# A change to a kernel

A Trainium2 kernel in raw Bass. Each change is traced through the code before it is run; then its result is given, and at the end why.

## The inputs

From the reference program:

~~~python
kernel_name = 'mk_xattn_ffn_d2_seqx_r8_4af030'
~~~

The reference program's inputs, by name, type and shape:

~~~text
x: float32 [64, 128, 128]
ctx_1024: float32 [64, 77, 128]
mask_BxS2_bk0: bool [64, 77]
L0_xattn_ln_x_w: float32 [128]
L0_xattn_ln_x_b: float32 [128]
L0_xattn_ln_l_w: float32 [128]
L0_xattn_ln_l_b: float32 [128]
L0_xattn_Wq: float32 [128, 512]
L0_xattn_Wkv: float32 [128, 1024]
L0_xattn_q_scale: float32 [64]
L0_xattn_k_scale: float32 [64]
L0_xattn_Wo: float32 [512, 128]
L0_xattn_ln_o_w: float32 [128]
L0_xattn_ln_o_b: float32 [128]
L0_ffn_weight_q: int8 [128, 128]
L0_ffn_weight_scale: float32 [128]
L0_ffn_bias: float32 [128]
L1_xattn_We: float32 [128, 128]
L1_xattn_W2: float32 [128, 128]
L1_ffn_Wr: float32 [8, 128]
L1_ffn_br: float32 [8]
L1_ffn_W1: float32 [8, 512, 128]
L1_ffn_b1: float32 [8, 512]
L1_ffn_W2: float32 [8, 128, 512]
L1_ffn_b2: float32 [8, 128]
~~~

## The kernel

This version passes the check below. Parts that the changes do not touch are left out, as marked.

~~~python
import math
from contextlib import ExitStack
import concourse.bass as bass
from concourse import mybir
F32 = mybir.dt.float32
F32R = mybir.dt.float32r
BF16 = mybir.dt.bfloat16
I32 = mybir.dt.int32
U32 = mybir.dt.uint32
I8 = mybir.dt.int8
U8 = mybir.dt.uint8
ALU = mybir.AluOpType
ACT = mybir.ActivationFunctionType
AX = mybir.AxisListType.X
P = 128
# ... lines 16 to 26 left out
G = 4
LOOP_FROM, LOOP_TURNS = 18, 10
AHEAD = 3
FILL = 20000
DEEP = 6
EARLY = 12
# ... lines 33 to 35 left out
def whole(nc, x_res, ctx_res, ident, w1_all, w2_all, table, sent, padded, sorted_rows, out, x, ctx, mask,
                     ln_x_w, ln_x_b, ln_l_w, ln_l_b, Wq, Wkv, q_scale, k_scale, Wo, ln_o_w, ln_o_b,
                     weight_q, weight_scale, bias, We, W2, Wr, br, F1, b1, F2, b2):
    B, S, D = x.shape
# ... lines 40 to 43 left out
    PAIRS = H // 2
    E, F = F1.shape[0], F1.shape[1]
    C = F // P
    XW = x_res.shape[2]
    PART = part_rows(B)
    NG = B // G
    assert S == P and D == P and INNER == PAIRS * P and 2 * DH == P and H == E and F == INNER
    with ExitStack() as stack:
        def sb(name, shape, dt=F32):
            return stack.enter_context(nc.sbuf_tensor(name, shape, dt))
        def sem(name):
            return stack.enter_context(nc.semaphore(name))
        fill = sb("fill", [P, 1, D + 3])
# ... lines 57 to 82 left out
        rstd = sb("rstd", [P, 2, 32])
# ... lines 84 to 155 left out
        before = sb("before", [P, E], BF16)
# ... lines 157 to 162 left out
        T, NA = table["iota_f"].shape[1], table["texp"].shape[1]
        W1C, W2C, TOK = F + C, F + D, B * P
        out_rows = out.rearrange("b s d -> (b s) d")
        texp_i, trow_i = table["texp_i"], table["trow_i"]
# ... lines 167 to 174 left out
        ps = stack.enter_context(nc.psum_tensor("ps", [P, 8, 512], F32))
# ... lines 176 to 197 left out
        setup_p = sem("setup_p")
# ... lines 199 to 209 left out
        rs_ready = sem("rs_ready")
# ... lines 211 to 240 left out
        names = ("setup_d", "setup_t", "setup_c", "routed", "b_in", "wT_done", "w_copied", "w_taken", "tot_done", "tot_copied",
# ... lines 242 to 245 left out
                 "sc_done", "nmax_done", "pr_done", "sinv_done", "vs_done", "out_done", "x3_done",
                 "cc_done", "tc_done", "tcT_done", "tc_copied", "cols_done", "lg_done", "lg_copied",
# ... lines 248 to 254 stand in the diff
        N_W, N_LATE = 7 * 16, 3 * 16
        SECOND = 7
        SETUP_V, SETUP_G, FIRST_G = 12, 10, 9
        SETUP_P = 10
        LAST = B + 10
        def rounds(run, eng):
            for j in range(-1, LOOP_FROM):
                run(j, j % 2, (j - 2) % 4, (j - 2) // 4 - 1)
            with eng.Fori(0, LOOP_TURNS) as turn:
                for n in range(4):
                    run(LOOP_FROM + 4 * turn + n, n % 2, n, (LOOP_FROM - 2) // 4 - 1 + turn, True)
# ... lines 266 to 270 left out
        def has(b, inside):
            return inside or 0 <= b < B
        def group(g, inside):
            return inside or 0 <= g < NG
        CHAINS = {B + 4: B + 7, B + 5: B + 8, B + 8: B + 9}
        def chained(j, inside):
            return inside or j <= B + 2 or j in CHAINS
        def chain(j, inside):
            if inside or j <= B + 2:
                return j + 4
            return max([B + 6] + [n for at, n in CHAINS.items() if at <= j])
        def after(eng, name, g, inside):
            if inside or g >= 0:
                eng.wait_ge(s[name], g + 1)
        def grp(res, g, w=slice(0, D)):
            return res[:, bass.ds(G * g, G), w]
# ... lines 287 to 293 stand in the diff
            return PLACES * (j - TAIL) + place - 1
        REST = range(PLACES * (LAST + 1 - TAIL) - 1, NA + 1)
        SECOND_PART = range(NA - 2, T + 1)
        def has_tile(k, part):
            return (0, NA)[part] <= k < (NA, T)[part]
        def past(eng, name, k):
            if k >= 0:
                eng.wait_ge(se[name], k + 1)
# ... lines 302 to 305 left out
        def _(sp):
            def ask(n):
                lot = lots[n]
                sp.dma_start(x_res[:, lot, 0:D], x[lot].rearrange("b s d -> s b d")).then_inc(ld_lot[n], 16)
                sp.wait_ge(ctx_zeroed, n + 1)
                sp.dma_start(ctx_res[0:M, lot, :], ctx[lot].rearrange("b m d -> m b d")).then_inc(ld_lot[n], 16)
            def arrived(n):
                sp.wait_ge(ld_lot[n], 32)
                sp.sem_inc(tokens_in, lots[n].stop - lots[n].start)
            def expert(e):
                sp.dma_start(w1_all[:, e, 0:F].rearrange("p (c d) -> p c d", d=D),
                             F1[e].rearrange("(c p) d -> p c d", p=P)).then_inc(ld_exp[e], 16)
                sp.dma_start(w2_all[:, e, 0:F], F2[e]).then_inc(ld_exp[e], 16)
            ask(0)
            for col, v in enumerate((ln_l_w, ln_l_b, ln_x_w, ln_x_b)):
                sp.dma_start(ln_cols[:, col:col + 1], v.rearrange("(p a) -> p a", a=1)).then_inc(ld_ln, 16)
            arrived(0)
            ask(1)
            sp.dma_start(qs_b[:, :], q_scale.partition_broadcast(P)).then_inc(ld_w, 16)
            sp.dma_start(ks_b[:, :], k_scale.partition_broadcast(P)).then_inc(ld_w, 16)
            sp.dma_start(mask_raw[0:B, 0:M], mask).then_inc(ld_w, 16)
# ... lines 327 to 329 left out
            sp.dma_start(lno_w[:, :], ln_o_w.partition_broadcast(P)).then_inc(ld_late, 16)
            sp.dma_start(lno_b[:, :], ln_o_b.partition_broadcast(P)).then_inc(ld_late, 16)
            for to, src in ((wq_raw[:, :], weight_q), (we_raw, We), (w2_raw, W2),
# ... lines 333 to 336 left out
                sp.dma_start(to, src, allow_slow_non_contiguous=True).then_inc(second_in, 16)
# ... lines 338 to 344 left out
            sp.wait_ge(setup_v, SETUP_V)
            sp.dma_start(sorted_rows[sorted_rows.shape[0] - E * P:, :].rearrange("(t p) w -> p t w", p=P),
                         fill[:, :, :].to_broadcast([P, E, D + 3])).then_inc(fill_out, 16)
            for e in range(E):
                sp.dma_start(w1_all[:, e, F:F + C], b1[e].rearrange("(c p) -> p c", p=P),
                             allow_slow_non_contiguous=True).then_inc(s["b_in"], 16)
                sp.dma_start(w2_all[:, e, F:F + D], b2[e].partition_broadcast(P)).then_inc(s["b_in"], 16)
            sp.wait_ge(fill_out, 16)
            sp.wait_ge(s["b_in"], 16 * 2 * E)
            def load(k):
# ... lines 355 to 379 stand in the diff
            for n in range(4):
                sp.wait_ge(se[f"out_sent{n}"], 16 * len(range(n, T, 4)))
        @block.scalar
        def _(act):
# ... lines 384 to 386 left out
            for col, v in enumerate((q_scale, k_scale)):
                for half in (0, 1):
# ... lines 389 to 402 stand in the diff
                    last.then_inc(se["relu_done"], 1)
            def first_weights():
                for n, bank, w in first_flips():
                    if n > 1:
                        act.wait_ge(s["wT_done"], n + 1)
                        nc.scalar.activation(w, ps[:, bank, :], ACT.Copy).then_inc(s["w_copied"], 1)
            def run(j, par, rho, g, inside=False):
# ... lines 410 to 426 left out
                if has(j, inside):
                    for kt in (0, 1):
                        act.wait_ge(v_done, 2 * j + kt + 1)
                        nc.scalar.activation(v_sb[:, par, kt, :, 0:DH], ps_v[kt].rearrange("p (h d) -> p h d", d=DH),
# ... lines 431 to 444 left out
                if not inside and 0 <= j < E - AHEAD:
                    act.wait_ge(s["wT_done"], 2 * (j + AHEAD) + 1)
                    nc.scalar.activation(w1_all[:, j + AHEAD, 0:F], ps[:, 7, :], ACT.Copy).then_inc(s["w_copied"], 1)
                    act.wait_ge(s["wT_done"], 2 * (j + AHEAD) + 2)
                    nc.scalar.activation(w2_all[:, j + AHEAD, 0:F], ps[:, 3, :], ACT.Copy).then_inc(s["w_copied"], 1)
# ... lines 450 to 459 left out
                if rho == 3 and group(g, inside):
                    after(act, "ke_done", g, inside)
                    nc.scalar.activation(ke_t[:, :, :], ps[:, 7, 0:G * M].rearrange("p (g m) -> p g m", m=M),
                                         ACT.Copy).then_inc(s["ke_copied"], 1)
                def roots():
                    if chained(j, inside):
                        act.wait_ge(var_ready, chain(j, inside))
                        if has(j + 1, inside):
                            act.wait_ge(ss_done, j + 2)
                        nc.scalar.activation(rs_ln[:, :], var_in[:, :], ACT.Ln,
                                             scale=float(2 ** LN_LIFT)).then_inc(ln_done, 1)
                        act.wait_ge(ln_done, chain(j, inside))
                        nc.scalar.activation(rs_y0[:, :], rs_ln[:, :], ACT.Exp, scale=-0.5,
# ... lines 473 to 479 stand in the diff
                if rho == 2 and group(g, inside):
                    after(act, "qT_done", g, inside)
# ... lines 482 to 485 left out
                def exps(units):
                    for n in units:
                        act.wait_ge(sim_done, 4 * j + n + 1)
                        nc.scalar.activation(prob[:, n // 2, n % 2 * INNER:(n % 2 + 1) * INNER], ps_s[n], ACT.Exp,
                                             bias=(mask_now[:, par:par + 1] if n > 1 else
                                                   neg_shift[:, 0:1])).then_inc(exp_done, 1)
                def scaled_tokens():
                    if has(j + 2, inside):
# ... lines 494 to 496 left out
                        for n, rows in enumerate((P, M)):
                            last = nc.scalar.activation(xc_t[:, par, n, 0:rows], ps_xc[:, n * P:n * P + rows], ACT.Identity,
                                                        scale=ln_cols[:, 2 * n:2 * n + 1], bias=ln_cols[:, 2 * n + 1:2 * n + 2])
                        last.then_inc(xct_sb, 1)
# ... lines 501 to 506 stand in the diff
                if not inside and j == -1:
                    first_weights()
# ... lines 509 to 518 left out
            run(-3, 1, 3, -3)
            act.wait_ge(ld_ln, 4 * 16)
            run(-2, 0, 0, -2)
# ... lines 522 to 528 stand in the diff
            nc.gpsimd.memset(ctx_res[:, lots[0], :], 0.0).then_inc(ctx_zeroed, 1)
            nc.gpsimd.memset(mask_f[:, :], 0.0).then_inc(setup_p, 1)
            nc.gpsimd.memset(ident[:, :], 0.0).then_inc(setup_p, 1)
            nc.gpsimd.memset(var_in[:, :], 1.0).then_inc(setup_p, 1)
            nc.gpsimd.memset(fill[:, :, 0:D + 2], 0.0).then_inc(setup_p, 1)
            nc.gpsimd.memset(fill[:, :, D + 2:D + 3].bitcast(I32), FILL).then_inc(setup_p, 1)
            nc.gpsimd.iota(ids[:, :], pattern=[[P, B]], base=0, channel_multiplier=1).then_inc(setup_p, 1)
            pool.wait_ge(setup_p, 6)
            nc.gpsimd.affine_select(out=ident[:, :], in_=ident[:, :], compare_op=ALU.not_equal, fill=1.0,
# ... lines 538 to 548 left out
            def store(k, part):
                if has_tile(k - 1, part):
                    past(pool, "fin", k - 1)
                    n = (k - 1) % 4
                    nc.gpsimd.indirect_dma_start(
                        out=out_rows,
                        out_offset=bass.IndirectOffsetOnAxis(ap=rows[:, k - 1, D + 2:D + 3].bitcast(U32), axis=0),
                        in_=o_now[:, n, :], in_offset=None, bounds_check=TOK - 1,
                        oob_is_err=False).then_inc(se[f"out_sent{n}"], 16)
            def scatter(g, lanes, inside):
                after(pool, "staged", g, inside)
                pool.sem_inc(s["stage_seen"], 1)
                for i in lanes:
                    nc.gpsimd.indirect_dma_start(
                        out=sorted_rows, out_offset=bass.IndirectOffsetOnAxis(ap=idx[:, i:i + 1], axis=0),
                        in_=stage[:, i, :], in_offset=None).then_inc(sent[i // 2], 16)
            def run(j, par, rho, g, inside=False):
# ... lines 566 to 568 left out
                if rho == 2 and group(g, inside):
                    after(pool, "x2_done", g - 1, inside)
                    pool.wait_ge(x1_done, G * (g + 1))
                    nc.gpsimd.tensor_tensor(xb[:, :, :], grp(x_res, g),
                                            bias_b[:, :].unsqueeze(1).to_broadcast([P, G, D]),
# ... lines 574 to 591 stand in the diff
                        if has(j, inside):
                            pool.wait_ge(v_done, 2 * j + 2)
                        pool.sem_inc(xct_seen, 1)
                        nc.gpsimd.tensor_copy(xc_hi[:, par, :, :], xc_t[:, par, :, :]).then_inc(hi_done, 1)
                        pool.wait_ge(hi_done, j + 3)
                        nc.gpsimd.tensor_tensor(xc_lo[:, par, :, :], xc_t[:, par, :, :],
                                                xc_hi[:, par, :, :].bitcast(F32), ALU.subtract).then_inc(lo_done, 1)
                if not inside and j == -2:
                    high_low()
                if has(j + 3, inside):
                    pool.wait_ge(xc_mv, j + 4)
                    nc.gpsimd.tensor_tensor(var_tmp[:, :], xc_stat[:, 1 - par, :, 1], var_mul[:, :],
# ... lines 604 to 606 left out
                if has(j - 2, inside):
                    pool.wait_ge(o_mv, j - 1)
                    last = nc.gpsimd.tensor_tensor(var_in[:, 26:27], o_stat[:, par, 1:2], var_add[:, 2:3], ALU.add)
                for at, name, stat, of, n in ((0, "a_mv", stat_a, g, G), (3, "b_mv", stat_b, g, 1),
                                              (2, "c_mv", stat_c, g - 1, 1)):
                    if rho == at and group(of, inside):
                        pool.wait_ge(s[name], n * (of + 1))
                        last = nc.gpsimd.tensor_tensor(var_in[:, 28:28 + G], stat[:, :, 1], var_add[:, 3:3 + G], ALU.add)
                if chained(j, inside):
                    n = chain(j, inside)
# ... lines 617 to 625 left out
                    nc.gpsimd.tensor_tensor(rstd[:, par, :], rs_t4[:, :], rs_t3[:, :], ALU.mult).then_inc(rs_ready, 1)
                if inside or j != -2:
                    high_low()
                if has(j, inside):
                    if inside or j > 1:
                        pool.wait_ge(x1_done, j - 1)
                    nc.gpsimd.tensor_tensor(x_b[:, par, :], one(x_res, j), lno_b[:, :], ALU.add).then_inc(xb_done, 1)
                if not inside and j == -1:
# ... lines 634 to 642 stand in the diff
                        scatter(g - 2, (2, 3), inside)
                if not inside and 0 <= j < len(lots) - 3:
                    nc.gpsimd.memset(ctx_res[:, lots[j + 3], :], 0.0).then_inc(ctx_zeroed, 1)
# ... lines 646 to 649 left out
            nc.gpsimd.memset(upper_f, 1.0).then_inc(setup_p, 1)
            nc.gpsimd.iota(rev_i[:, :], pattern=[[-1, E]], base=E, channel_multiplier=0).then_inc(setup_p, 1)
            nc.gpsimd.iota(part_i[:, :], pattern=[[PART, E]], base=0, channel_multiplier=0).then_inc(setup_p, 1)
# ... lines 653 to 660 stand in the diff
            nc.gpsimd.affine_select(out=upper_f, in_=upper_f, compare_op=ALU.is_gt, fill=0.0,
                                    base=0, pattern=[[1, P]], channel_multiplier=-1).then_inc(setup_p, 1)
            rounds(run, pool)
            for k in REST:
                store(k, 0)
            for k in SECOND_PART:
# ... lines 667 to 678 stand in the diff
                    past(dve, "relu_done", k - 2)
                    nc.vector.tensor_copy(w1_now[n], flat(w1_all[:, bass.ds(e, 1), :])).then_inc(se["w1_set"], 1)
                    past(dve, "fin", k - 2)
                    nc.vector.tensor_tensor(xb2[:, n, :], row[:, 0:D], flat(w2_all[:, bass.ds(e, 1), F:W2C]),
                                            ALU.add).then_inc(se["xb_set"], 1)
            def finish(k, part):
                if has_tile(k - 1, part):
                    n = (k - 1) % 4
                    if k > 4:
                        dve.wait_ge(se[f"out_sent{n}"], 16 * ((k - 1) // 4))
                    if k == 1:
                        dve.wait_ge(onT_done, B)
                    past(dve, "xb_set", k - 1)
                    past(dve, "y_done", k - 1)
                    nc.vector.tensor_tensor(o_now[:, n, :], ps_y[(k - 1) % 2], xb2[:, n, :], ALU.add).then_inc(se["fin"], 1)
# ... lines 694 to 698 left out
            tend, nt, nta, skip_a = table["tend"], table["ntile"], table["ntile_a"], table["skip_a"]
            def whole_tiles(dst, part):
                step(nc.vector.tensor_scalar(dst, table["total"][:, :], 1.0 / P, part, ALU.mult, ALU.add))
# ... lines 702 to 711 left out
            def tiles_ended(end, skip, n):
                wide, ended = [P, n, E], table["ended"][:, 0:n, :]
                step(nc.vector.tensor_tensor(ended, table["iota_f"][:, 0:n].unsqueeze(2).to_broadcast(wide),
                                             end.unsqueeze(1).to_broadcast(wide), ALU.is_ge))
                step(nc.vector.reduce_sum(table["texp"][:, 0:n], ended, AX))
                return ended, skip.unsqueeze(1).to_broadcast(wide)
            def tiles_listed(ended, skip, lo, n, start, scale):
                step(nc.vector.tensor_tensor(ended, ended, skip, ALU.mult))
                step(nc.vector.reduce_sum(table["trow"][:, 0:n], ended, AX))
# ... lines 721 to 732 stand in the diff
                if j == TOTAL_AT + 1:
                    end = running_sum(nta[:, :])
                    step(nc.vector.tensor_scalar(table["end_a"][:, :], end, float(NA), None, ALU.min))
                    step(nc.vector.tensor_copy(nta[:, 0:1], table["end_a"][:, 0:1]))
                    step(nc.vector.tensor_tensor(nta[:, 1:E], table["end_a"][:, 1:E], table["end_a"][:, 0:E - 1],
                                                 ALU.subtract))
                    step(nc.vector.tensor_scalar(skip_a[:, :], nta[:, :], -float(P), float(PART), ALU.mult, ALU.add))
                if j == TOTAL_AT + 2:
                    step(nc.vector.tensor_copy(table["jump"][:, E - 1:E], skip_a[:, E - 1:E]))
                    step(nc.vector.scalar_tensor_tensor(table["jump"][:, 0:E - 1], nta[:, 1:E], float(P), skip_a[:, 0:E - 1],
                                                        ALU.mult, ALU.add))
                    step(nc.vector.tensor_scalar(table["row_b"][:, :], table["iota_f"][:, 0:T - NA], nta[:, 0:1], float(P),
                                                 ALU.add, ALU.mult))
                    tiles_ended(table["end_a"][:, :], skip_a[:, :], NA)
                if j == TOTAL_AT + 3:
                    wide = [P, NA, E]
                    tiles_listed(table["ended"][:, :, :], skip_a[:, :].unsqueeze(1).to_broadcast(wide), 0, NA,
# ... lines 750 to 759 stand in the diff
            def last_table(piece):
                if piece == 0:
                    whole_tiles(nt[:, :], (P - 1.0) / P - 0.5 + 0.5 / P)
                    step(nc.vector.tensor_tensor(nt[:, :], nt[:, :], nta[:, :], ALU.subtract))
                if piece == 1:
                    last_end.append(running_sum(nt[:, :]))
                if piece == 2:
                    step(nc.vector.scalar_tensor_tensor(table["skip"][:, :], nt[:, :], -float(P), table["jump"][:, :],
                                                        ALU.mult, ALU.add))
                    tiles_ended(last_end[0], table["skip"][:, :], T - NA)
                if piece == 3:
                    tiles_listed(table["ended"][:, 0:T - NA, :],
                                 table["skip"][:, :].unsqueeze(1).to_broadcast([P, T - NA, E]), NA, T - NA,
                                 table["row_b"][:, :], 1.0)
                    assert n_r[0] == TABLE_R
            def window(j, par, rho, g, inside):
                last_stat = 1 - par
                if rho == 0:
                    if group(g - 2, inside):
                        after(dve, "lg_done", g - 2, inside)
                        bias_all = br_b[:, :].unsqueeze(1).to_broadcast([P, G, E])
# ... lines 781 to 785 left out
                        nc.vector.tensor_tensor(cand[:, :, :], lg[:, :, :], lmax[:, :].unsqueeze(2).to_broadcast([P, G, E]),
# ... lines 787 to 796 left out
                    if group(g - 1, inside):
                        dve.wait_ge(rs_ready, chain(j - 1, inside))
# ... lines 799 to 802 left out
                if rho == 1:
# ... lines 804 to 806 left out
                    if group(g, inside):
                        dve.wait_ge(rs_ready, chain(j - 1, inside))
# ... lines 809 to 822 left out
                if rho == 2:
# ... lines 824 to 832 left out
                    if group(g - 1, inside):
# ... lines 834 to 839 left out
                        dve.sem_inc(s["c_seen"], 1)
# ... lines 841 to 843 left out
                if rho == 3:
                    if group(g, inside):
# ... lines 846 to 854 left out
                        dve.sem_inc(s["x2_seen"], 1)
# ... lines 856 to 859 left out
                        dve.sem_inc(s["b_seen"], 1)
# ... lines 861 to 863 left out
            def later(j, par, rho, g, inside):
                last_stat = 1 - par
                if rho == 0 and group(g - 2, inside):
# ... lines 867 to 876 left out
                    nc.vector.tensor_tensor(before[:, :], before[:, :], gsum[:, :],
                                            ALU.add).then_inc(s["before_done"], 1)
# ... lines 879 to 891 left out
                if rho == 3 and group(g - 1, inside):
                    dve.wait_ge(rs_ready, chain(j - 1, inside))
                    nc.vector.tensor_copy(grp(x_res, g - 1, slice(D, D + 1)), stat_c[:, :, 0:1])
                    nc.vector.tensor_copy(grp(x_res, g - 1, slice(D + 1, D + 2)),
                                          rstd[:, last_stat, 28:28 + G].unsqueeze(2)).then_inc(s["cols_done"], 1)
# ... lines 897 to 912 left out
            def scales():
                dve.wait_ge(ld_w, N_W)
                nc.vector.tensor_copy(mask_f[0:B, 0:M], mask_raw[0:B, 0:M]).then_inc(setup_v, 1)
# ... lines 916 to 934 left out
            def first_weights():
                for n, bank, w in first_flips():
                    if n < 2:
                        dve.wait_ge(s["wT_done"], n + 1)
                        nc.vector.tensor_copy(w, ps[:, bank, :]).then_inc(s["w_taken"], 1)
            def run(j, par, rho, g, inside=False):
# ... lines 941 to 953 left out
                if has(j - 2, inside):
                    nc.vector.bn_aggr(o_stat[:, par, :], o6[:, :]).then_inc(o_mv, 1)
                    dve.wait_ge(o_mv, j - 1)
                    nc.vector.scalar_tensor_tensor(o_c[:, par, :], ps_o, o_stat[:, par, 0:1],
# ... lines 958 to 960 left out
                if has(j + 3, inside):
                    for n in (0, 1):
                        last = nc.vector.bn_aggr(xc_stat[:, 1 - par, n, :], bn6[:, n, :])
                    last.then_inc(xc_mv, 1)
                if has(j - 3, inside) and rho != 1:
                    if not has(j - 2, inside):
                        dve.wait_ge(s["a_bn"], j - 2)
# ... lines 968 to 984 stand in the diff
                if has(j + 1, inside):
                    for n in range(3):
# ... lines 987 to 991 left out
                    nc.vector.tensor_scalar(var_in[:, 0:3 * H], sumsq[:, :], L2_EPS * L2_EPS, None,
                                            ALU.max).then_inc(ss_done, 1)
# ... lines 994 to 1000 stand in the diff
                    nc.vector.reciprocal(rden[:, :, :], ps_pv[:, :, :, DH]).then_inc(rl_done, 1)
                    dve.wait_ge(rl_done, j)
                    nc.vector.tensor_tensor(o_n[:, :].rearrange("p (b h d) -> p b h d", b=2, d=DH), ps_pv[:, :, :, 0:DH],
                                            rden[:, :, :].unsqueeze(3).to_broadcast(four), ALU.mult).then_inc(on_done, 1)
# ... lines 1005 to 1010 left out
                if has(j + 1, inside) or has(j + 3, inside) or has(j - 2, inside):
                    dve.wait_ge(rs_ready, j + 4)
                if has(j + 1, inside):
                    for n in range(3):
                        nc.vector.tensor_tensor(qk_hat[:, n * INNER:(n + 1) * INNER].rearrange("p (h d) -> p h d", d=DH),
                                                ps_qk[:, n, :].rearrange("p (h d) -> p h d", d=DH),
                                                rstd[:, par, n * H:(n + 1) * H].unsqueeze(2).to_broadcast([P, H, DH]),
                                                ALU.mult).then_inc(scaled, 1)
                if has(j + 3, inside):
                    for n, res in enumerate((x_res, ctx_res)):
                        last = nc.vector.tensor_scalar(xc_hat[:, 1 - par, n, :], one(res, j + 3),
                                                       xc_stat[:, 1 - par, n, 0:1], rstd[:, par, 24 + n:25 + n],
                                                       ALU.subtract, ALU.mult)
                    last.then_inc(hat_ready, 1)
                if has(j - 2, inside):
                    dve.wait_ge(o_cent, j - 1)
                    dve.wait_ge(xb_done, j - 1)
                    nc.vector.scalar_tensor_tensor(one(x_res, j - 2), o_c[:, par, :], rstd[:, par, 26:27], x_b[:, par, :],
                                                   ALU.mult, ALU.add).then_inc(x1_done, 1)
                if not tail(j, inside):
                    send(j, rho, g, inside)
                if not inside and TOTAL_AT <= j < TAIL:
                    first_table(j)
                if tail(j, inside):
                    finish(tile_no(j, 2), 0)
            dve.wait_ge(setup_p, 6)
            dve.sem_inc(setup_v, 1)
# ... lines 1038 to 1044 stand in the diff
                nc.vector.tensor_copy(part_f[:, :], part_i[:, :])
                dve.wait_ge(second_in, 16 * SECOND)
                nc.vector.tensor_copy(wq_f, wq_raw[:, :]).then_inc(s["setup_d"], 1)
            def run_and_setup(j, par, rho, g, inside=False):
                run(j, par, rho, g, inside)
                if not inside and j == -1:
                    dve.wait_ge(ld_late, N_LATE)
# ... lines 1052 to 1064 stand in the diff
            def product(dst, tok_hi, tok_lo, w):
                nc.tensor.matmul(dst, tok_hi, w_hi[:, w:w + INNER], start=True, stop=False)
                nc.tensor.matmul(dst, tok_hi, w_lo[:, w:w + INNER], start=False, stop=False)
# ... lines 1068 to 1073 left out
            def flip(bank, raw):
                for c in range(C):
                    last = nc.tensor.transpose(ps[:, bank, c * P:(c + 1) * P], raw[:, c * P:(c + 1) * P], ident[:, :])
# ... lines 1077 to 1129 left out
            def slot_c(j, rho, g, inside):
# ... lines 1131 to 1134 left out
                if rho == 0 and group(g - 2, inside):
# ... lines 1136 to 1138 left out
                    for i in range(G - 1):
                        nc.tensor.matmul(g_small[:, (i + 1) * E:], ones_pp[:, :],
                                         onehot[:, i:i + 1, :].to_broadcast([P, G - 1 - i, E]), start=False, stop=False)
                    nc.tensor.matmul(g_small, ones_pp[:, :], before[:, :].unsqueeze(1).to_broadcast([P, G, E]),
# ... lines 1143 to 1156 left out
                if rho == 3 and group(g - 1, inside):
                    after(pe, "tc_done", g - 1, inside)
                    if group(g, inside):
                        after(pe, "ya_done", g, inside)
                    for i in range(G):
# ... lines 1162 to 1167 stand in the diff
                                     (3, "ya_done", g), (3, "tc_copied", g - 1)):
                    if rho == at and group(of, inside):
                        after(pe, name, of, inside)
            def seven_emptied(j, rho, g, inside):
                if not inside and 0 <= j < E - AHEAD:
                    pe.wait_ge(s["w_copied"], 4 + 2 * j + 1)
                for at, name, of in ((0, "tb_copied", g - 1), (1, "vs_done", g - 1), (2, "ctx_copied", g),
                                     (3, "ke_copied", g)):
                    if rho == at and group(of, inside):
                        after(pe, name, of, inside)
            def tile(k, part):
                if has_tile(k - 1, part):
                    e = pe.value_load(texp_i[0:1, k - 1:k], min_val=0, max_val=E - 1)
                if has_tile(k + 1, part):
                    past(pe, "t_set", k + 1)
                    if k == 0:
                        pe.wait_ge(exp_done, 4 * B)
                    nc.tensor.transpose(ps_t[(k + 1) % 2], t_now[:, (k + 1) % 4, :], ident[:, :]).then_inc(se["T_done"], 1)
                if has_tile(k, part):
                    past(pe, "t_copied", k)
                    past(pe, "w1_set", k)
                    for c in range(C):
                        last = nc.tensor.matmul(ps_h[k % 2][:, c * P:(c + 1) * P], w1_now[k % 4][:, c * P:(c + 1) * P],
                                                t_t[:, k % 4, :], start=True, stop=True)
                    last.then_inc(se["h_done"], 1)
                if has_tile(k - 1, part):
                    past(pe, "relu_done", k - 1)
                    past(pe, "fin", k - 3)
                    for c in range(C):
                        last = nc.tensor.matmul(ps_y[(k - 1) % 2], h_t[:, (k - 1) % 2, c, :],
                                                flat(w2_all[:, bass.ds(e, 1), c * P:(c + 1) * P]), start=c == 0, stop=c == C - 1)
                    last.then_inc(se["y_done"], 1)
            def count():
                nc.tensor.matmul(ps[:, 3, 0:E], ones_pp[:, :], before[:, :], start=True, stop=True).then_inc(s["tot_done"], 1)
            def run(j, par, rho, g, inside=False):
# ... lines 1203 to 1214 left out
                if has(j, inside):
                    if inside or j > 0:
                        pe.wait_ge(exp_done, 4 * j)
                    for kt in (0, 1):
                        last = product(ps_v[kt], xc_hi[:, par, kt, :], xc_lo[:, par, kt, :], 2 * INNER)
                        last.then_inc(v_done, 1)
                slot_b(j, rho, g, inside)
                if tail(j, inside):
                    tile(tile_no(j, 1), 0)
                def weighted(heads):
                    for h in heads:
                        dst = ps[:, 3 if h < H // 2 else 4, h % (H // 2) * VW:(h % (H // 2) + 1) * VW]
                        at = (h % 2 * PAIRS + h // 2) * P
                        for kt in (0, 1):
                            for half in (0, DH):
                                last = nc.tensor.matmul(dst[half:half + DH, :], prob[:, kt, at + half:at + half + DH],
                                                        v_sb[:, 1 - par, kt, h, :], start=kt == 0, stop=kt == 1)
                    return last
                if has(j + 1, inside):
                    pe.wait_ge(lo_done, j + 2)
                    for n, (src, w) in enumerate(((0, 0), (0, INNER), (1, INNER))):
# ... lines 1236 to 1240 left out
                        last = product(ps_qk[:, n, :], xc_hi[:, 1 - par, src, :], xc_lo[:, 1 - par, src, :], w)
                        last.then_inc(qk_done, 1)
                slot_c(j, rho, g, inside)
# ... lines 1244 to 1254 stand in the diff
                if has(j - 1, inside):
                    weighted(range(H // 2)).then_inc(pv_done, 1)
# ... lines 1257 to 1271 left out
                if has(j + 2, inside):
# ... lines 1273 to 1275 left out
                    for n, rows in enumerate((P, M)):
                        last = nc.tensor.transpose(ps_xc[:, n * P:n * P + rows], xc_hat[0:rows, par, n, :],
# ... lines 1278 to 1302 left out
            def run_and_setup(j, par, rho, g, inside=False):
                run(j, par, rho, g, inside)
                if not inside and j == -1:
# ... lines 1306 to 1312 left out
                    nc.tensor.transpose(ps[:, 5, 0:P], mask_f[:, :], ident[:, :]).then_inc(s_maskT, 1)
            rounds(run_and_setup, pe)
            after(pe, "before_done", NG - 1, False)
            count()
            for k in REST:
                tile(k, 0)
            for k in SECOND_PART:
                tile(k, 1)
def part_rows(B):
    return B * P + P
def layers(nc, x, ctx, mask, ln_x_w, ln_x_b, ln_l_w, ln_l_b, Wq, Wkv, q_scale, k_scale, Wo, ln_o_w, ln_o_b,
           weight_q, weight_scale, bias, We, W2, Wr, br, F1, b1, F2, b2, out):
    B, S, D = x.shape
    M = ctx.shape[1]
    E = Wr.shape[0]
    mask = mask.bitcast(U8).rearrange("(b m) -> b m", m=M)
    weight_q = weight_q.bitcast(I8).rearrange("(o i) -> o i", i=D)
    tiles = B * S // P + E - 1
    first = EARLY * G * S // P - (E - 1)
    sorted_rows = nc.dram_tensor("sorted_rows", (E * part_rows(B) + E * P, D + 3), F32, kind="Internal").ap()
    F = F1.shape[1]
    with ExitStack() as stack:
        def sb(name, shape):
            return stack.enter_context(nc.sbuf_tensor(name, shape, F32))
        ident = sb("ident", [P, P])
# ... lines 1338 to 1345 stand in the diff
        sent = [stack.enter_context(nc.semaphore(f"sent{n}")) for n in range(2)]
        padded = stack.enter_context(nc.semaphore("padded"))
        x_res = stack.enter_context(nc.sbuf_tensor("x_res", [P, tiles, D + 3], F32))
        ctx_res = stack.enter_context(nc.sbuf_tensor("ctx_res", [P, B, D], F32))
        whole(nc, x_res, ctx_res, ident, w1_all, w2_all, table, sent, padded, sorted_rows, out, x, ctx, mask,
# ... lines 1351 to 1372 left out
~~~

## The check

Each version is built for the chip and then run in the instruction-level simulator with its race detector on. The run must end, and the outputs must be finite and agree with the reference within bounds. A version can fail by a data race, a semaphore race, a deadlock, NaN or inf, wrong values, a read of memory that it has not written, or a refusal by the build. The simulator fills memory that was never written with NaN and refuses most reads of bytes that still belong to an earlier tile. The race detector takes semaphore waits and drains, with what follows from them, as order. Queue order serves between TensorE's matmuls and transposes, except in the row-tile case below; on another engine it does not order a compute instruction's write after an earlier compute instruction's read, whatever the distance. It also counts as data races, when nothing orders them, two engines on one PSUM bank and 32-partition quadrant, reads included; two matmuls from different row tiles of one tiling mode into one bank and quadrant; and two Pool instructions in which different Q7 cores both read or both write the same 16 partitions, the cores being counted from each operand's start partition. A wait on an engine's compute instruction covers its earlier compute instructions. Most reads of SBUF or PSUM bytes last written under another tensor's name are refused, padding included.

## Change 1, to the kernel above

~~~diff
--- before.py
+++ after.py
@@ -248,7 +248,7 @@
                  "lmax_done", "ge_done", "cand_done", "cmax_done", "oh_done", "rank_done", "place_done", "gsum_done",
                  "own_done", "before_done", "slot_done", "staged")
         s = {n: sem("m_" + n) for n in names}
-        tile_names = ("rows_in", "w1_set", "t_set", "T_done", "t_copied", "h_done", "relu_done", "y_done", "xb_set", "fin",
+        tile_names = ("w1_set", "t_set", "T_done", "t_copied", "h_done", "relu_done", "y_done", "xb_set", "fin",
                       "out_sent0", "out_sent1", "out_sent2", "out_sent3")
         se = {n: sem("e_" + n) for n in tile_names}
         ld = [sem(f"e_ld{n}") for n in range(DEEP)]
@@ -287,7 +287,7 @@
         def one(res, b):
             return res[:, bass.ds(b, 1), 0:D].rearrange("p a d -> p (a d)")
         TAIL, PLACES = B, 3
-        TOTAL_AT = 4 * (EARLY + 2) + 3
+        TOTAL_AT, PAD_AT = 4 * (EARLY + 2) + 3, 4 * (NG + 1) + 3
         def tail(j, inside):
             return not inside and j >= TAIL
         def tile_no(j, place):
@@ -355,25 +355,22 @@
                 row = sp.value_load(trow_i[0:1, k:k + 1], min_val=0, max_val=E * PART + (E - 1) * P)
                 sp.dma_start(rows[:, k, :], sorted_rows[bass.ds(row, P), :]).then_inc(ld[k % DEEP], 16)
             def load_part(lo, hi):
-                for k in range(lo, lo + DEEP):
-                    if k >= 2 * DEEP and k - DEEP < lo:
+                for k in range(lo, hi):
+                    if k >= DEEP:
                         sp.wait_ge(ld[k % DEEP], 16 * (k // DEEP))
                     load(k)
-                for k in range(lo, hi):
-                    sp.wait_ge(ld[k % DEEP], 16 * (k // DEEP + 1))
-                    sp.sem_inc(se["rows_in"], 1)
-                    if k + DEEP < hi:
-                        load(k + DEEP)
             sp.wait_ge(s["routed"], FIRST_R)
             for half in (0, 1):
                 sp.wait_ge(sent[half], 32 * EARLY)
             load_part(0, NA)
             sp.wait_ge(s["routed"], PAD_R)
             for e in range(E):
-                row = sp.value_load(table["pad_i"][0:1, e:e + 1], min_val=0, max_val=(E - 1) * PART + B * P)
-                sp.dma_start(sorted_rows[bass.ds(row, P), :], table["fill"][:, :]).then_inc(padded, 16)
+                row = sp.value_load(table["pad_i"][0:1, e:e + 1], min_val=0, max_val=(E - 1) * PART + (B - G) * P)
+                sp.dma_start(sorted_rows[bass.ds(row, (G + 1) * P), :].rearrange("(t p) w -> p t w", p=P),
+                             fill[:, :, :].to_broadcast([P, G + 1, D + 3])).then_inc(padded, 16)
+                if e > 0:
+                    sp.wait_ge(padded, 16 * e)
             sp.wait_ge(s["routed"], TABLE_R)
-            sp.wait_ge(padded, 16 * E)
             for half in (0, 1):
                 sp.wait_ge(sent[half], 8 * B)
             load_part(NA, T)
@@ -389,14 +386,14 @@
                     act.dma_start(scale_col[half * DH:(half + 1) * DH, col:col + 1],
                                   v.rearrange("(p a) -> p a", a=1)).then_inc(ld_w, 16)
             act.dma_start(wo_sb[:, :, :], Wo.rearrange("(t p) d -> p t d", p=P)).then_inc(ld_late, 16)
-            def tile(k, part):
-                if has_tile(k + 1, part):
-                    past(act, "T_done", k + 1)
+            def tile(k, part, four=0, inside=False):
+                if inside or has_tile(k + 1, part):
+                    past(act, "T_done", k + 4 * four + 1)
                     if k == -1:
                         act.wait_ge(lo_done, B)
                     nc.scalar.activation(t_t[:, (k + 1) % 4, :], ps_t[(k + 1) % 2], ACT.Copy).then_inc(se["t_copied"], 1)
-                if has_tile(k, part):
-                    past(act, "h_done", k)
+                if inside or has_tile(k, part):
+                    past(act, "h_done", k + 4 * four)
                     for c in range(C):
                         last = nc.scalar.activation(h_t[:, k % 2, c, :], ps_h[k % 2][:, c * P:(c + 1) * P], ACT.Relu,
                                                     bias=w1_now[k % 4][:, F + c:F + c + 1])
@@ -473,7 +470,6 @@
                                              bias=lift_bias[:, 0:1]).then_inc(y0_done, 1)
                 if tail(j, inside):
                     tile(tile_no(j, 1), 0)
-                    roots()
                 if rho == 0 and group(g - 1, inside):
                     after(act, "tbT_done", g - 1, inside)
                     nc.scalar.activation(tb_t[:, :, :], g_seven, ACT.Copy).then_inc(s["tb_copied"], 1)
@@ -501,6 +497,8 @@
                 if not inside and j == -2:
                     scaled_tokens()
                 if tail(j, inside):
+                    roots()
+                if tail(j, inside):
                     tile(tile_no(j, 2), 0)
                 else:
                     roots()
@@ -522,7 +520,13 @@
             rounds(run, act)
             for k in REST:
                 tile(k, 0)
-            for k in SECOND_PART:
+            at, turns = NA, (T - 1 - NA) // 4
+            for k in range(NA - 2, at):
+                tile(k, 1)
+            with act.Fori(0, turns) as turn:
+                for n in range(4):
+                    tile(at + n, 1, turn, True)
+            for k in range(at + 4 * turns, T + 1):
                 tile(k, 1)
         @block.gpsimd
         def _(pool):
@@ -574,18 +578,18 @@
                                             ALU.add).then_inc(s["xb2_done"], 1)
                 if rho in (1, 2) and (inside or 0 <= g - 2 < NG - 1):
                     scatter(g - 2, (2 * rho - 2, 2 * rho - 1), inside)
-                if rho == 3 and group(g - 1, inside):
+                def centred(j, g):
                     after(pool, "tcT_done", g - 2, inside)
                     after(pool, "x3_done", g - 1, inside)
-                    pool.wait_ge(rs_ready, chain(j - 1, inside))
+                    pool.wait_ge(rs_ready, chain(j, inside))
                     nc.gpsimd.tensor_tensor(t_c[:, :, :], grp(x_res, g - 1),
                                             stat_c[:, :, 0:1].to_broadcast([P, G, D]), ALU.subtract).then_inc(s["cc_done"], 1)
                     after(pool, "cc_done", g - 1, inside)
                     nc.gpsimd.tensor_tensor(t_c[:, :, :], t_c[:, :, :],
-                                            rstd[:, 1 - par, 28:28 + G].unsqueeze(2).to_broadcast([P, G, D]),
+                                            rstd[:, j % 2 if tail(j, inside) else 1 - par, 28:28 + G].unsqueeze(2).to_broadcast([P, G, D]),
                                             ALU.mult).then_inc(s["tc_done"], 1)
-                if tail(j, inside):
-                    store(tile_no(j, 0), 0)
+                if rho == 3 and group(g - 1, inside) and not tail(j, inside):
+                    centred(j - 1, g)
                 def high_low():
                     if has(j + 2, inside):
                         pool.wait_ge(xct_sb, j + 3)
@@ -634,9 +638,13 @@
                     pool.wait_ge(setup_v, SETUP_V)
                 if has(j + 1, inside):
                     nc.gpsimd.tensor_copy(mask_now[:, 1 - par:2 - par], mask_bias[:, bass.ds(j + 1, 1)]).then_inc(mask_set, 1)
+                if rho == 2 and tail(j, inside) and group(g - 1, inside):
+                    centred(j, g)
                 if tail(j, inside):
+                    store(tile_no(j, 0), 0)
                     store(tile_no(j, 1), 0)
                     if g - 2 == NG - 1 and rho == 0:
+                        pool.wait_ge(padded, 16 * E)
                         scatter(g - 2, (0, 1), inside)
                     store(tile_no(j, 2), 0)
                     if g - 2 == NG - 1 and rho == 0:
@@ -653,8 +661,6 @@
             nc.gpsimd.iota(table["iota_i"][:, :], pattern=[[1, table["iota_i"].shape[1]]], base=0,
                            channel_multiplier=0).then_inc(setup_p, 1)
             nc.gpsimd.iota(table["base_i"][:, :], pattern=[[PART, E]], base=0, channel_multiplier=0).then_inc(setup_p, 1)
-            nc.gpsimd.memset(table["fill"][:, 0:D + 2], 0.0).then_inc(setup_p, 1)
-            nc.gpsimd.memset(table["fill"][:, D + 2:D + 3].bitcast(I32), FILL).then_inc(setup_p, 1)
             nc.gpsimd.memset(before[:, :], 0.0).then_inc(setup_p, 1)
             nc.gpsimd.memset(ones_pp[:, :], 1.0).then_inc(setup_p, 1)
             pool.wait_ge(setup_p, 7)
@@ -667,12 +673,15 @@
                 store(k, 1)
         @block.vector
         def _(dve):
+            number = {}
+            def look_up(k, part):
+                if has_tile(k + 2, part):
+                    number[k + 2] = dve.value_load(texp_i[0:1, k + 2:k + 3], min_val=0, max_val=E - 1)
             def prep(k, part):
                 if has_tile(k + 2, part):
-                    n = (k + 2) % 4
-                    e = dve.value_load(texp_i[0:1, k + 2:k + 3], min_val=0, max_val=E - 1)
+                    n, e = (k + 2) % 4, number[k + 2]
                     past(dve, "T_done", k - 2)
-                    past(dve, "rows_in", k + 2)
+                    dve.wait_ge(ld[(k + 2) % DEEP], 16 * ((k + 2) // DEEP + 1))
                     row = rows[:, k + 2, :]
                     nc.vector.tensor_scalar(t_now[:, n, :], row[:, 0:D], row[:, D:D + 1], row[:, D + 1:D + 2],
                                             ALU.subtract, ALU.mult).then_inc(se["t_set"], 1)
@@ -721,12 +730,12 @@
                 step(nc.vector.tensor_scalar(texp_i[:, lo:lo + n], table["texp"][:, 0:n], float(E - 1), None, ALU.min))
                 step(nc.vector.scalar_tensor_tensor(trow_i[:, lo:lo + n], start, scale, table["trow"][:, 0:n],
                                                     ALU.mult, ALU.add))
-            def first_total():
-                dve.wait_ge(s["tot_done"], 1)
+            def copy_total(n):
+                dve.wait_ge(s["tot_done"], n)
                 nc.vector.tensor_copy(table["total"][:, :], ps[:, 3, 0:E]).then_inc(s["tot_copied"], 1)
+                dve.wait_ge(s["tot_copied"], n)
             def first_table(j):
                 if j == TOTAL_AT:
-                    dve.wait_ge(s["tot_copied"], 1)
                     step(nc.vector.tensor_copy(table["iota_f"][:, :], table["iota_i"][:, 0:T]))
                     step(nc.vector.tensor_copy(table["base_f"][:, :], table["base_i"][:, :]))
                     whole_tiles(nta[:, :], 0.5 / P - 0.5)
@@ -750,10 +759,7 @@
                                  table["iota_f"][:, 0:NA], float(P))
                     assert n_r[0] == FIRST_R
             last_end = []
-            def last_total():
-                dve.wait_ge(s["tot_done"], 2)
-                nc.vector.tensor_copy(table["total"][:, :], ps[:, 3, 0:E]).then_inc(s["tot_copied"], 1)
-                dve.wait_ge(s["tot_copied"], 2)
+            def pad_starts():
                 step(nc.vector.tensor_tensor(table["pad_f"][:, :], table["base_f"][:, :], table["total"][:, :], ALU.add))
                 step(nc.vector.tensor_copy(table["pad_i"][:, :], table["pad_f"][:, :]))
                 assert n_r[0] == PAD_R
@@ -968,17 +974,22 @@
                     nc.vector.bn_aggr(stat_a[:, (rho + 3) % 4, :], bn_a[:, :]).then_inc(s["a_mv"], 1)
                 if tail(j, inside):
                     if j == TAIL:
+                        look_up(-2, 0)
+                        look_up(-1, 0)
                         dve.wait_ge(sim_done, 4 * B)
                         prep(-2, 0)
                     prep(tile_no(j, 0), 0)
+                    look_up(tile_no(j, 1), 0)
                 window(j, par, rho, g, inside)
                 if tail(j, inside):
                     finish(tile_no(j, 0), 0)
                     prep(tile_no(j, 1), 0)
+                    look_up(tile_no(j, 2), 0)
                     if rho != 0:
                         later(j, par, rho, g, inside)
                     finish(tile_no(j, 1), 0)
                     prep(tile_no(j, 2), 0)
+                    look_up(tile_no(j + 1, 0), 0)
                     if rho == 0:
                         later(j, par, rho, g, inside)
                         send(j, rho, g, inside)
@@ -994,7 +1005,10 @@
                 if not tail(j, inside):
                     later(j, par, rho, g, inside)
                 if not inside and j == TOTAL_AT:
-                    first_total()
+                    copy_total(1)
+                if not inside and j == PAD_AT:
+                    copy_total(2)
+                    pad_starts()
                 if has(j - 1, inside):
                     dve.wait_ge(pv_done, j)
                     four = [P, 2, H // 2, DH]
@@ -1038,7 +1052,7 @@
             run(-3, 1, 3, -3)
             run(-2, 0, 0, -2)
             def setup_second():
-                dve.wait_ge(setup_p, 16)
+                dve.wait_ge(setup_p, 14)
                 nc.vector.tensor_copy(ident_bf[:, :], ident[:, :])
                 nc.vector.tensor_copy(upper[:, :], upper_f)
                 nc.vector.tensor_copy(rev_f[:, :], rev_i[:, :])
@@ -1052,13 +1066,18 @@
                     bias_of_mask()
                     setup_second()
             rounds(run_and_setup, dve)
-            last_total()
+            copy_total(3)
             for k in REST:
                 prep(k, 0)
-                last_table(k - REST[0])
+                look_up(k + 1, 0)
+                if k < REST[2]:
+                    for piece in (0, 1):
+                        last_table(2 * (k - REST[0]) + piece)
                 finish(k, 0)
+            look_up(SECOND_PART[0], 1)
             for k in SECOND_PART:
                 prep(k, 1)
+                look_up(k + 1, 1)
                 finish(k, 1)
         @block.tensor
         def _(pe):
@@ -1162,6 +1181,8 @@
                         last = nc.tensor.transpose(g_three[:, i, :], t_c[:, i, :], ident[:, :])
                     last.then_inc(s["tcT_done"], 1)
             def three_emptied(j, rho, g, inside):
+                if not inside and j in (TOTAL_AT, PAD_AT):
+                    pe.wait_ge(s["tot_copied"], 1 if j == TOTAL_AT else 2)
                 if not inside and 0 <= j < E - AHEAD:
                     pe.wait_ge(s["w_copied"], 4 + 2 * j + 2)
                 for at, name, of in ((0, "place_done", g - 2), (1, "pr_done", g - 1), (2, "qt_copied", g),
@@ -1244,11 +1265,10 @@
                 if has(j - 1, inside):
                     pe.wait_ge(exp_done, 4 * j)
                     weighted(range(H // 2, H))
-                if not inside and j == TOTAL_AT:
+                if not inside and j in (TOTAL_AT, PAD_AT):
                     after(pe, "pr_done", g - 1, inside)
-                    after(pe, "before_done", EARLY - 1, inside)
+                    after(pe, "before_done", g - 2, inside)
                     count()
-                    pe.wait_ge(s["tot_copied"], 1)
                 if tail(j, inside):
                     tile(tile_no(j, 2), 0)
                 three_emptied(j, rho, g, inside)
@@ -1338,8 +1358,7 @@
         w1_all = sb("w1_all", [P, E, F + F // P])
         w2_all = sb("w2_all", [P, E, F + D])
         shapes = dict(total=[E], iota_f=[tiles], base_f=[E], ntile=[E], ntile_a=[E], tend=[2, E], end_a=[E], skip=[E],
-                      skip_a=[E], jump=[E], pad_f=[E], row_b=[tiles - first], ended=[first, E], texp=[first], trow=[first],
-                      fill=[D + 3])
+                      skip_a=[E], jump=[E], pad_f=[E], row_b=[tiles - first], ended=[first, E], texp=[first], trow=[first])
         table = {name: sb("table_" + name, [P] + shape) for name, shape in shapes.items()}
         for name, size in (("iota_i", tiles + tiles % 2), ("base_i", E), ("pad_i", E), ("texp_i", tiles), ("trow_i", tiles)):
             table[name] = stack.enter_context(nc.sbuf_tensor("table_" + name, [P, size], I32))
~~~

### Trace

1. Hunks in order:
- `rows_in` is dropped and `PAD_AT` added.
- SP's `load_part` waits on `ld` only. Pads become `(G + 1) * P` rows from `fill`, with a wait on `padded` inside the loop. The full `padded` wait leaves SP.
- ACT `tile` gains `four, inside`, `roots()` moves later in the tail, and the second part runs in `Fori`.
- Pool gets `centred`, moved stores and `wait_ge(padded, 16 * E)`. Two memsets of `table["fill"]` go.
- DVE gets `look_up`, a direct `ld` wait, `copy_total`, `pad_starts`, 16 to 14 on `setup_p`, and two table pieces per trip.
- PE counts at both points, with the `tot_copied` wait moved into `three_emptied`. `table["fill"]` is gone.

2. Row loads. Does one `ld` semaphore carry two loads? Load k first does `sp.wait_ge(ld[k % DEEP], 16 * (k // DEEP))`. Load 0 has no wait, load 6 waits ld[0] >= 16, and load 12 waits 32. DVE waits `16 * ((k + 2) // DEEP + 1)`, which is 16 for row 0 and 32 for row 6. Load 6 starts only after load 0 posted all 16, so each threshold belongs to one DMA. With B = 64 and E = 8 taken as an example, NA = 41 and T = 71; load 41 waits ld[5] >= 96, met by load 35. This closes.

3. Pad geometry. At `PAD_AT` = B + 7, j - 2 = 4NG + 5, so rho = 1, g = NG and g - 2 = NG - 2. `after(pe, "before_done", g - 2, inside)` makes the count cover all groups but the last. That group adds at most 4P rows to an expert, and its last tile rounds up by less than P, so 5P rows suffice. The largest start is (B - 4)P in the expert and ends at (B + 1)P = PART. There is no overlap with the next expert. Scatters in flight from groups up to NG - 2 write below the total. The source broadcast has the form already used for the initial fill.

4. Who orders pads before the last scatter and the second loads? Pool waits `padded, 16 * E` at j = B + 10 before `scatter(g - 2, (0, 1), inside)`. SP then waits `sent[half]` >= 8B, which includes those scatters. The removed SP wait is covered through Pool.

5. The wait inside the pad loop. The lines are `sp.dma_start(...).then_inc(padded, 16)` and then `if e > 0: sp.wait_ge(padded, 16 * e)`. By hand:
- e = 0: issued, no wait.
- e = 1: issued, then wait >= 16, with pads 0 and 1 both possibly in flight.
- e = 4: issued, then wait >= 64. Nothing proved pad 3 complete beforehand, so two or more may be in flight.
- e = 7: issued, then wait >= 112, again with pad 7 outstanding.

Can different increments meet the wait? The Trainium skill's DMA page says a DMA posts its 16 as up to sixteen separate engine completions, that two in-flight DMAs sharing a semaphore let the later one's early completions fill the count of the earlier, and that completion is not FIFO per issuing engine. So >= 16 at e = 1 can be met by some increments of pad 0 and some of pad 1. No line between the two issues waits. Data is unaffected, because Pool's 128 covers all eight, but the intermediate wait is ambiguous.

6. Is this pattern already tolerated elsewhere? `ld_lot`, `fill_out` and `b_in` are waited at full totals. `out_sent{n}` is split by slot. For `sent` at 32 * EARLY, the lines gating restaging are left out. No printed wait is a partial threshold with two plainly unordered DMAs, so the loop in step 5 stands as new.

7. Totals. `copy_total(1)`, `(2)` and `(3)` match three counts. PE places `three_emptied` after tile place 2 at `PAD_AT`. Does DVE need that tile before copying? Its `finish` at place 1 needs `y_done` from PE's tile at place 1, before the count. There is no cycle. The old final count also ran into tiles with no copy wait, so the tile banks are separate from bank 3.

8. Pieces and lookups. REST starts at 32. k = 32 runs pieces 0, 1 and k = 33 runs 2, 3. `number` is filled for 0 and 1 at TAIL, then one ahead; `look_up(SECOND_PART[0], 1)` supplies row NA. This closes.

9. `setup_p`: six early increments plus upper, two iotas, two table iotas, before, ones and affine give 14. This matches.

10. `centred`. At tail rho = 2 it reads `rstd[:, j % 2, ...]`, the plane just written. The old read one turn later used `1 - par`, the same plane. `rs_ready` is waited with `chain(j)`. Could Pool's rewrite at j + 2 race its read? Pool's waits on its own later root steps cover earlier ones; the root steps are partly left out.

11. ACT loop. In the example, turns = 29 // 4 = 7, k runs 41 to 68, then 69 to 71 follow. Modulo 4 and 2 indices repeat over four. `past` evaluates `if k >= 0` on an expression of `turn`, where other helpers guard with `inside`. Whether the builder accepts that comparison is not printed, and no verdict rests on it.

12. Moved `roots()`: it still follows tile place 1 and precedes place 2, the position it has outside the tail relative to the flips. `var_ready` from Pool comes before Pool's stores, so no cycle appears.

13. Weighing. Geometry, totals and lookups close. The `padded` wait is met first among the established faults: from e = 1 it admits increments of two unordered DMAs on every schedule that reaches it. The loop-expression comparison is a lesser risk of refusal. The forecast is a semaphore race on `padded`.

Verdict before the run: it fails with a semaphore race (chance of passing: 33 in 100).

### Result

The version failed with a semaphore race.

~~~text
SemaphoreRace: SP (I-782) waits for semaphore $102 padded >= 16, which can be met by SP (I-765) (incremented it to 16) and also by SP (I-779) (incremented it to 32): on hardware the wait may pass after either.
~~~

## Trying a fix

Step 5 found it: I-765 and I-779 fit pads 0 and 1, and I-782 fits the wait at e = 1 for `padded` >= 16. A repair needs each partial wait ahead of the next pad's issue. No other printed wait shows the slip.

~~~diff
--- before.py
+++ after.py
@@ -367,8 +367,8 @@
             for e in range(E):
                 row = sp.value_load(table["pad_i"][0:1, e:e + 1], min_val=0, max_val=(E - 1) * PART + (B - G) * P)
+                if e > 0:
+                    sp.wait_ge(padded, 16 * e)
                 sp.dma_start(sorted_rows[bass.ds(row, (G + 1) * P), :].rearrange("(t p) w -> p t w", p=P),
                              fill[:, :, :].to_broadcast([P, G + 1, D + 3])).then_inc(padded, 16)
-                if e > 0:
-                    sp.wait_ge(padded, 16 * e)
             sp.wait_ge(s["routed"], TABLE_R)
             for half in (0, 1):
~~~

Before pad e is issued, only pads 0 to e - 1 can have added to `padded`, so 16 * e is their full total and every later increment is ordered after the wait. Pool's 16 * E still covers the last pad before the final scatter. The count is unchanged and SP waits on nothing but its own DMAs, so no cycle arises. The remaining risk is a fault that the first one hid, in `centred`, the second count or the ACT loop. Chance of passing: 79 in 100.

The patched version passed the check.

The run confirms that the moved wait removes the race; the patched version was not run on a chip. The patch cures the ambiguous threshold but adds more order than needed: each pad now waits for the one before it, so pads that the change let be in flight together no longer overlap. No access needs that order, because Pool waits for all of `16 * E`. The sentence in the try that a repair "needs each partial wait ahead of the next pad's issue" is too strict: by the rule, deleting the partial wait would also remove the race. No other printed place needs mending.

## Why change 1 failed

A wait for at least a count is sound when any increment that it does not count is ordered after the wait, or after the increments that it does count. The error message names a wait that breaks this rule, and the Trainium skill's DMA page gives the mechanism. Before the change the loop had no partial wait, only `sp.wait_ge(padded, 16 * E)` after it.

A chip would likely not be harmed (not run). An early pass only lets SP issue the next pad sooner. The pads read a constant `fill` and their ranges stay apart.

The trace in hindsight. The forecast before the first run was right. Step 5 decided it: "So >= 16 at e = 1 can be met by some increments of pad 0 and some of pad 1." Steps 3 and 4 hold as well: the pads do not overlap, and Pool waits for all of them, so no access depended on the partial wait. Recounted: `PAD_AT` = B + 7 gives rho = 1 and g = NG, the last scatter starts at j = B + 10, and `setup_p` reaches 14. Step 6 on `sent` and step 10 on the root steps rested partly on left-out lines. Step 11's doubt about `past` with a loop expression is settled: the simulator ran the program, so the build accepted it, and the patched version keeps that code and passes.

To carry over. When a wait for all but the newest DMA is added to a loop on one semaphore, check whether the newest is already in flight: a partial threshold is sound if the later DMA's increments are ordered after the wait, or after the increments that the wait counts, and it races if they are ordered after neither. Separately, check whether any access depends on the wait before judging harm on a chip.
